# A change to a kernel

A Trainium2 kernel in raw Bass. Each change is traced through the code before it is run; then its result is given, and at the end why.

## The inputs

From the reference program:

~~~python
kernel_name = 'mk_recurrent_d2_jaxref_r8_03f8a8'
~~~

The reference program's inputs, by name, type and shape:

~~~text
L0_attn_x: float32 [8, 512, 128]
L0_attn_Wz: float32 [128, 128]
L0_attn_bz: float32 [128]
L0_attn_Wx: float32 [128, 128]
L0_attn_bx: float32 [128]
L0_attn_WB: float32 [128, 16]
L0_attn_bB: float32 [16]
L0_attn_WC: float32 [128, 16]
L0_attn_bC: float32 [16]
L0_attn_Wdt: float32 [128, 128]
L0_attn_bdt: float32 [128]
L0_attn_A_log: float32 [128, 16]
L0_attn_Wout: float32 [128, 128]
L0_attn_bout: float32 [128]
L0_ffn_router_w: float32 [8, 128]
L0_ffn_w1_w: float32 [8, 512, 128]
L0_ffn_w1_b: float32 [8, 512]
L0_ffn_w2_w: float32 [8, 128, 512]
L0_ffn_w2_b: float32 [8, 128]
L0_ffn_wg_w: float32 [8, 512, 128]
L0_ffn_wg_b: float32 [8, 512]
L1_attn_WQ: float32 [128, 128]
L1_attn_WK: float32 [128, 128]
L1_attn_WV: float32 [128, 128]
L1_ffn_w_ln1: float32 [128]
L1_ffn_Wq: float32 [128, 1024]
L1_ffn_Wkva: float32 [128, 48]
L1_ffn_Wkvb: float32 [16, 512]
L1_ffn_Wo: float32 [1024, 128]
L1_ffn_w_ln2: float32 [128]
L1_ffn_Wgate: float32 [128, 8]
L1_ffn_expert_bias: float32 [8]
L1_ffn_Wg: float32 [8, 128, 64]
L1_ffn_Wu: float32 [8, 128, 64]
L1_ffn_Wd: float32 [8, 64, 128]
L1_ffn_sWg: float32 [1, 128, 64]
L1_ffn_sWu: float32 [1, 128, 64]
L1_ffn_sWd: float32 [1, 64, 128]
~~~

## The kernel

This version passes the check below. Parts that the changes do not touch are left out, as marked.

~~~python
from contextlib import ExitStack
import numpy as np
import concourse.bass as bass
from concourse import mybir
ALU = mybir.AluOpType
ACT = mybir.ActivationFunctionType
AX = mybir.AxisListType.X
F32 = mybir.dt.float32
BF16 = mybir.dt.bfloat16
F32R = mybir.dt.float32r
U32 = mybir.dt.uint32
P = 128
B, L = 8, 512
J = L // P
NS = 16
E, FF = 8, 512
FT = FF // P
H, HP = 16, 8
ROPE, LAT = 32, 16
KD = ROPE + LAT + 1
I1 = 64
MT = E * I1 // P
EPS = 1e-5
MASKED = -1e30
T = B * J
NT = T * 2 + E
PASSES = 4
TP = NT // PASSES
XW = 3 * FF
XB = 2 * FF + P
WEIGHTS = [
# ... lines 32 to 36 left out
    ("before", [P, P]), ("ones", [P, P]), ("steps", [P, T]), ("tiles", [P, NT]),
# ... lines 38 to 42 left out
SETUP_ONLY = {"sel_bc", "sel_comb", "mask", "mask_t", "wq_nope_t", "wkvb_t", "wo_nope", "a_log", "bexp"}
LAYER0_ONLY = {"wexp", "before", "steps", "tiles", "router0"}
LATE = {"wexp", "cos", "sin", "wk", "wk_swap", "wq_swap", "wq1", "wk1", "wv1", "wg1", "wu1", "wd1", "ln1", "ln2", "one_row",
        "sel_den", "wlat", "router1", "bias1"}
BROADCAST = {"bout", "bias1"}
def two_layers(nc, x, w, out, xs, ys):
    with ExitStack() as ctx:
        def sb(name, shape, dt=F32):
            return ctx.enter_context(nc.sbuf_tensor(name, shape, dt))
        def sems(names, scope=ctx):
            return [scope.enter_context(nc.semaphore(n)) for n in names.split()]
        def sems_of_stage(names, scope, taken):
            first = setup_rows.num + 1 + len(taken)
            found = [scope.enter_context(nc.semaphore(n, num=first + i)) for i, n in enumerate(names.split())]
            taken += found
            return found
        c = {name: sb("c_" + name, shape) for name, shape in WEIGHTS
             if name not in SETUP_ONLY | LAYER0_ONLY}
        bank = [ctx.enter_context(nc.psum_tensor(f"bank{i}", [P, 2, L], F32)) for i in range(4)]
        def bk(i):
            return bank[i // 2][:, i % 2, :]
# ... lines 64 to 79 left out
        expert_of = only0.enter_context(nc.sbuf_tensor("expert_of", [P, NT], U32))
        bias16 = only0.enter_context(nc.sbuf_tensor("bias16", [3, E * XB], BF16))
        ones16 = only0.enter_context(nc.sbuf_tensor("ones16", [3, P], BF16))
        for name, shape in WEIGHTS:
            if name in LAYER0_ONLY:
                c[name] = only0.enter_context(nc.sbuf_tensor("c_" + name, shape, F32))
        rows_scattered, rows_gathered, late_in = sems("rows_scattered rows_gathered late_in")
        (setup_in, setup_mm, setup_act, setup_dve, setup_done, setup_bias, setup_rows) = sems(
            "setup_in setup_mm setup_act setup_dve setup_done setup_bias setup_rows")
        with ExitStack() as own:
            for name, shape in WEIGHTS:
                if name in SETUP_ONLY:
                    c[name] = own.enter_context(nc.sbuf_tensor("c_" + name, shape, F32))
            bias_part = own.enter_context(nc.sbuf_tensor("bias_part", [P, 3, E * XB // P], BF16))
            bias_rest = own.enter_context(nc.sbuf_tensor("bias_rest", [P, 2, E * XB // P], F32))
            with nc.Block() as block:
                @block.sync
                def _(sp):
                    for name, shape in WEIGHTS:
                        if name not in LATE:
                            src = w[name].partition_broadcast(P) if name in BROADCAST else w[name]
                            sp.dma_start(c[name][:, :], src).then_inc(setup_in, 16)
                    sp.wait_ge(setup_bias, 5)
                    for part in range(3):
                        sp.dma_start(bias16[part:part + 1, :], bias_part[:, part, :]).then_inc(setup_rows, 16)
                    sp.wait_ge(setup_rows, 48)
# ... lines 106 to 142 left out
                def _(act):
                    act.wait_ge(setup_in, 16 * (len(WEIGHTS) - len(LATE)))
                    nc.scalar.activation(neg_a[:], c["a_log"][:], ACT.Exp).then_inc(setup_act, 1)
                @block.tensor
                def _(pe):
                    pe.wait_ge(setup_in, 16 * (len(WEIGHTS) - len(LATE)))
                    for h in range(H):
                        nc.tensor.matmul(bk(0)[:, h * LAT:(h + 1) * LAT], c["wq_nope_t"][:, h * P:(h + 1) * P],
                                         c["wkvb_t"][:, h * LAT:(h + 1) * LAT], start=True, stop=True)
                    for h in range(H):
                        s, g = h % 4, h // 4
                        last = nc.tensor.matmul(bk(2)[32 * s:32 * s + LAT, g * P:(g + 1) * P],
                                                c["wkvb_t"][:, h * LAT:(h + 1) * LAT],
                                                c["wo_nope"][:, h * P:(h + 1) * P], start=True, stop=True)
                    last.then_inc(setup_mm, 1)
# ... lines 158 to 162 left out
        layer1(nc, sems_of_stage, bk, bank, c, x, ys, out, locals())
def chain_of(eng, sem):
    count = [0]
    def link(ins):
        count[0] += 1
        ins.then_inc(sem, 1)
        eng.wait_ge(sem, count[0])
    return link
def span(taken):
    return range(taken[0].num, taken[0].num + len(taken))
def flat(t):
    return t.rearrange("p a b -> p (a b)")
SCAN_SEMS = ("sc_copied sc_proj sc_dt_parts sc_dt_read sc_bc32 sc_bc16 sc_dt sc_u sc_tanh sc_a sc_spread sc_hc sc_added sc_yz sc_out_psum sc_done "
             "sc_act_chain sc_dve_chain")
def scan_tiles(nc, ctx):
    def sb(name, shape, dt=F32):
        return ctx.enter_context(nc.sbuf_tensor("sc_" + name, shape, dt))
    return dict(
        xn_t=sb("xn_t", [P, L]), relu_dt=sb("relu_dt", [P, L]), log_dt=sb("log_dt", [P, L]), dt=sb("dt", [P, L]),
        bc32=sb("bc32", [96, L]), r1=sb("r1", [96, L]), r2=sb("r2", [96, L]), mid=sb("mid", [96, L], BF16),
        bc16=sb("bc16", [96, L], BF16), z=sb("z", [P, L]), u=sb("u", [P, L]), a_bar=sb("a_bar", [P, 4, L]),
        ub=sb("ub", [P, L]), state=sb("state", [P, L]), hc=sb("hc", [P, 2, L]), y=sb("y", [P, L]), yz=sb("yz", [P, L]),
        rows=sb("rows", [P, J, P]))
class Scan:
    def __init__(self, nc, t, c, bk, s):
        self.nc, self.t, self.c, self.bk, self.s = nc, t, c, bk, s
        self.v = t["scan"]
    def copy_in(self, pool, batch):
        v, s = self.v, self.s
        self.nc.gpsimd.tensor_copy(v["xn_t"][:], self.t["xn_t_all"][:, bass.ds(batch * L, L)]).then_inc(s["sc_copied"], 1)
    def project(self, pe, what):
        mm, v, s, c, bk = self.nc.tensor.matmul, self.v, self.s, self.c, self.bk
        w, o, rows = {"dt": (c["wdt"], 6, P), "bc": (c["wbc"], 7, 96), "x": (c["wx"], 6, P), "z": (c["wz"], 7, P)}[what]
        if what == "dt":
            pe.wait_ge(s["sc_copied"], 1)
        elif what == "x":
            pe.wait_ge(s["sc_dt_read"], 1)
        elif what == "z":
            pe.wait_ge(s["sc_bc32"], 1)
        mm(bk(o)[0:rows, :], w[:], v["xn_t"][:], start=True, stop=True).then_inc(s["sc_proj"], 1)
    def spread(self, pe, n):
        mm, v, s, bk = self.nc.tensor.matmul, self.v, self.s, self.bk
        if n == 0:
            pe.wait_ge(s["sc_bc16"], 1)
            pe.wait_ge(s["sc_u"], 1)
            pe.wait_ge(s["sc_tanh"], 1)
        else:
            pe.wait_ge(s["sc_hc"], n)
        mm(bk(6), self.t["sel_bc"][:, n, :], v["bc16"][:], start=True, stop=True)
        mm(bk(7), self.t["sel_bc"][:, NS + n, :], v["bc16"][:], start=True, stop=True).then_inc(s["sc_spread"], 1)
    def project_out(self, pe):
        mm, v, s = self.nc.tensor.matmul, self.v, self.s
        pe.wait_ge(s["sc_yz"], 1)
        for j in range(J):
            last = mm(self.bk(6)[:, j * P:(j + 1) * P], v["yz"][:, j * P:(j + 1) * P], self.c["wout"][:], start=True, stop=True)
        last.then_inc(s["sc_out_psum"], 1)
    def take_bc(self, act):
        af, v, s = self.nc.scalar.activation, self.v, self.s
        act.wait_ge(s["sc_proj"], 2)
        af(v["bc32"][:], self.bk(7)[0:96, :], ACT.Identity, bias=self.c["bbc"][:]).then_inc(s["sc_act_chain"], 1)
        act.wait_ge(s["sc_act_chain"], 1)
        af(v["bc16"][:], v["bc32"][:], ACT.Copy).then_inc(s["sc_bc32"], 1)
    def take_dt(self, act):
        af, v, s, c = self.nc.scalar.activation, self.v, self.s, self.c
        act.wait_ge(s["sc_proj"], 2)
        af(v["log_dt"][:], self.bk(6), ACT.Abs, bias=c["bdt"][:]).then_inc(s["sc_act_chain"], 1)
        af(v["relu_dt"][:], self.bk(6), ACT.Relu, bias=c["bdt"][:]).then_inc(s["sc_dt_read"], 1)
        act.wait_ge(s["sc_act_chain"], 2)
        af(v["log_dt"][:], v["log_dt"][:], ACT.Exp, scale=-1.0).then_inc(s["sc_act_chain"], 1)
        act.wait_ge(s["sc_proj"], 3)
        af(v["z"][:], self.bk(7), ACT.Tanh, bias=self.t["half_bz"][:], scale=0.5).then_inc(s["sc_tanh"], 1)
    def logarithm(self, act):
        s, v = self.s, self.v
        act.wait_ge(s["sc_act_chain"], 3)
        self.nc.scalar.activation(v["log_dt"][:], v["log_dt"][:], ACT.Ln, bias=1.0).then_inc(s["sc_dt_parts"], 1)
    def decay(self, act, n):
        s, v = self.s, self.v
        if n == 0:
            act.wait_ge(s["sc_dt"], 1)
        if n >= 4:
            act.wait_ge(s["sc_hc"], n - 3)
        self.nc.scalar.activation(v["a_bar"][:, n % 4, :], v["dt"][:], ACT.Exp,
                                  scale=self.t["neg_a"][:, n:n + 1]).then_inc(s["sc_a"], 1)
    def add(self, eng, n):
        s, v = self.s, self.v
        eng.wait_ge(s["sc_hc"], n + 1)
        if n == 0:
            eng.tensor_copy(v["y"][:], v["hc"][:, 0, :]).then_inc(s["sc_added"], 1)
        else:
            eng.wait_ge(s["sc_added"], n)
            eng.tensor_tensor(v["y"][:], v["y"][:], v["hc"][:, n % 2, :], ALU.add).then_inc(s["sc_added"], 1)
    def split_bc(self, dve):
        ve, v, s = self.nc.vector, self.v, self.s
        self.link = link = chain_of(dve, s["sc_dve_chain"])
        dve.wait_ge(s["sc_bc32"], 1)
        link(ve.tensor_tensor(v["r1"][:], v["bc32"][:], v["bc16"][:], ALU.subtract))
        ve.tensor_copy(v["bc16"][32:64, :], v["r1"][32:64, :])
        link(ve.tensor_copy(v["mid"][:], v["r1"][:]))
        link(ve.tensor_tensor(v["r2"][:], v["r1"][:], v["mid"][:], ALU.subtract))
        ve.tensor_copy(v["bc16"][64:96, :], v["r2"][64:96, :]).then_inc(s["sc_bc16"], 1)
    def make_u(self, dve):
        ve, v, s = self.nc.vector, self.v, self.s
        dve.wait_ge(s["sc_dt_parts"], 1)
        ve.tensor_tensor(v["dt"][:], v["relu_dt"][:], v["log_dt"][:], ALU.add).then_inc(s["sc_dt"], 1)
        dve.wait_ge(s["sc_proj"], 4)
        dve.wait_ge(s["sc_dt"], 1)
        ve.scalar_tensor_tensor(v["u"][:], self.bk(6), self.c["bx"][:], v["dt"][:], ALU.add, ALU.mult).then_inc(s["sc_u"], 1)
    def step(self, dve, n):
        ve, v, s, link = self.nc.vector, self.v, self.s, self.link
        dve.wait_ge(s["sc_spread"], n + 1)
        if n == 0:
            dve.wait_ge(s["sc_u"], 1)
        link(ve.tensor_tensor(v["ub"][:], v["u"][:], self.bk(6), ALU.mult))
        dve.wait_ge(s["sc_a"], n + 1)
        if n >= 1:
            dve.wait_ge(s["sc_hc"], n)
        link(ve.tensor_tensor_scan(v["state"][:], v["a_bar"][:, n % 4, :], v["ub"][:], 0.0, ALU.mult, ALU.add))
        if n >= 2:
            dve.wait_ge(s["sc_added"], n - 1)
        ve.tensor_tensor(v["hc"][:, n % 2, :], v["state"][:], self.bk(7), ALU.mult).then_inc(s["sc_hc"], 1)
    def gate(self, dve):
        dve.wait_ge(self.s["sc_added"], NS)
        v = self.v
        self.nc.vector.scalar_tensor_tensor(v["yz"][:], v["z"][:], 1.0, v["y"][:], ALU.add, ALU.mult).then_inc(self.s["sc_yz"], 1)
    def finish(self, dve):
        dve.wait_ge(self.s["sc_out_psum"], 1)
        self.nc.vector.scalar_tensor_tensor(self.v["rows"][:], self.bk(6).rearrange("p (j d) -> p j d", j=J), 0.5,
                                            self.c["bout"][:].unsqueeze(1).to_broadcast([P, J, P]),
                                            ALU.mult, ALU.add).then_inc(self.s["sc_done"], 1)
        dve.wait_ge(self.s["sc_done"], 1)
def route(nc, sems_of_stage, bk, c, x, xs, t):
    xn_t_all, eps = t["xn_t_all"], t["eps"]
    taken = []
    with ExitStack() as own:
        def sb(name, shape, dt=F32):
            return own.enter_context(nc.sbuf_tensor(name, shape, dt))
# ... lines 299 to 325 left out
        with nc.Block() as block:
            @block.sync
            def _(sp):
                for b in range(B):
                    sp.dma_start(rows_all[:, b * J:(b + 1) * J, :], x_v[b]).then_inc(x_landed[b], 16)
                sp.wait_ge(s["zeroed"], 1)
                fill = xs.rearrange("(q p r) d -> q p (r d)", q=8, p=P)
                for q in range(8):
                    sp.dma_start(fill[q], zeros[:]).then_inc(s["filled"], 16)
                for name, _ in WEIGHTS:
                    if name in LATE:
                        src = t["w"][name].partition_broadcast(P) if name in BROADCAST else t["w"][name]
                        sp.dma_start(c[name][:, :], src).then_inc(t["late_in"], 16)
                sp.wait_ge(t["late_in"], 16 * len(LATE))
# ... lines 340 to 382 left out
            @block.gpsimd
            def _(pool):
                nc.gpsimd.memset(zeros[:], 0.0).then_inc(s["zeroed"], 1)
                pool.wait_ge(s["xnt_ready"], 1)
                scan.copy_in(pool, 0)
                pool.wait_ge(s["filled"], 16 * 8)
                pool.wait_ge(s["slots_ready"], 1)
                for i in range(T):
                    for k in range(2):
                        nc.gpsimd.indirect_dma_start(
                            out=xs, out_offset=bass.IndirectOffsetOnAxis(ap=t["slot2"][:, k, i:i + 1], axis=0),
                            in_=rows_all[:, i, :], in_offset=None).then_inc(scattered, 16)
                pool.wait_ge(scattered, 16 * 2 * T)
            @block.vector
            def _(dve):
# ... lines 398 to 420 left out
                for k in range(2):
                    link(v.scalar_tensor_tensor(chosen[:], rank[:], float(k), prob[:], ALU.is_equal, ALU.mult))
                    link(v.tensor_reduce(t["gate2"][:, k, 0:T].unsqueeze(2), chosen[:], AX, ALU.add))
                v.tensor_scalar(picked[:], rank[:], 1.5, None, ALU.is_lt).then_inc(s["picked_ready"], 1)
                dve.wait_ge(s["counts_psum"], 1)
                counts = bk(0)[:, 0:T * E].rearrange("p (i e) -> p e i", e=E)
# ... lines 427 to 464 left out
def experts0(nc, sems_of_stage, bk, c, xs, ys, t):
    wexp, bias16, ones16, expert_of = c["wexp"], t["bias16"], t["ones16"], t["expert_of"]
    taken = []
    with ExitStack() as own:
        def sb(name, shape, dt=F32):
            return own.enter_context(nc.sbuf_tensor(name, shape, dt))
# ... lines 471 to 478 left out
        with nc.Fori(0, PASSES) as b:
            with nc.Block() as block:
                @block.sync
                def _(sp):
                    half = TP // 2
                    for h, sem in enumerate(("rows_in", "rows2_in")):
                        rows = xs[bass.ds(b * (TP * P) + h * (half * P), half * P)]
                        sp.dma_start(xrow[:, h * half:(h + 1) * half, :], rows.rearrange("(m p) d -> p m d", p=P)).then_inc(s[sem], 16)
                    for h in range(2):
                        sp.wait_ge(s["yrow_ready"], (h + 1) * half)
                        rows = ys[bass.ds(b * (TP * P) + h * (half * P), half * P)]
                        sp.dma_start(rows.rearrange("(m p) d -> p m d", p=P), yrow[:, h * half:(h + 1) * half, :]).then_inc(s["y_out"], 16)
                    sp.wait_ge(s["y_out"], 32)
                @block.tensor
# ... lines 493 to 495 left out
                    def turn_rows(m):
                        if m == 0:
                            pe.wait_ge(s["rows_in"], 16)
                        if m == TP // 2:
                            pe.wait_ge(s["rows2_in"], 16)
                        if m >= 1:
                            pe.wait_ge(s["xcol_ready"], m)
                        nc.tensor.transpose(bk(6)[:, 0:P], xrow[:, m, :], c["ident"][:]).then_inc(s["xcol_psum"], 1)
                    def up(m):
                        pair = 2 * (m % 2)
                        experts[m] = pe.value_load(expert_of[0:1, bass.ds(b * TP + m, 1)], min_val=0, max_val=E - 1)
                        if m >= 2:
                            pe.wait_ge(s["hid_ready"], m - 1)
                        pe.wait_ge(s["xcol_ready"], m + 1)
                        for half, sem in ((0, "gate_psum"), (1, "up_psum")):
                            mm(bk(pair + half), ones16[:], bias16[:, bass.ds(experts[m] * XB + half * FF, FF)], start=True, stop=False)
                            mm(bk(pair + half), xcol[:, m % 3, :], wexp[:, bass.ds(experts[m] * XW + half * FF, FF)],
                               start=False, stop=True).then_inc(s[sem], 1)
                    def turn_hidden(m):
                        pe.wait_ge(s["hid_ready"], m + 1)
                        if m >= 2:
                            pe.wait_ge(s["hid_t_ready"], m - 1)
                        for f in range(FT):
                            last = nc.tensor.transpose(bk(4 + m % 2)[:, f * P:(f + 1) * P], hid[:, m % 2, f * P:(f + 1) * P], c["ident"][:])
                        last.then_inc(s["hid_t_psum"], 1)
                    def down(m):
                        pe.wait_ge(s["hid_t_ready"], m + 1)
                        if m >= 1:
                            pe.wait_ge(s["yrow_ready"], m)
                        mm(bk(7)[:, 0:P], ones16[:], bias16[:, bass.ds(experts[m] * XB + 2 * FF, P)], start=True, stop=False)
                        for f in range(FT):
                            last = mm(bk(7)[:, 0:P], hid_t[:, m % 2, f * P:(f + 1) * P],
                                      wexp[:, bass.ds(experts[m] * XW + (2 * FF + f * P), P)], start=False, stop=(f == FT - 1))
                        last.then_inc(s["down_psum"], 1)
# ... lines 530 to 543 left out
                    def take_rows(m):
                        act.wait_ge(s["xcol_psum"], m + 1)
                        if m >= 3:
                            act.wait_ge(s["up_psum"], m - 2)
                        af(xcol[:, m % 3, :], bk(6)[:, 0:P], ACT.Copy).then_inc(s["xcol_ready"], 1)
# ... lines 549 to 564 left out
                def _(dve):
                    v = nc.vector
                    for m in range(TP + 2):
                        if m < TP:
                            dve.wait_ge(s["up_psum"], m + 1)
                            dve.wait_ge(s["gel_ready"], m + 1)
                            if m >= 2:
                                dve.wait_ge(s["hid_t_psum"], m - 1)
                            v.tensor_tensor(hid[:, m % 2, :], bk(1 + 2 * (m % 2)), gel[:, m % 2, :], ALU.mult).then_inc(s["hid_ready"], 1)
                        if m >= 2:
                            dve.wait_ge(s["down_psum"], m - 1)
                            v.tensor_copy(yrow[:, m - 2, :], bk(7)[:, 0:P]).then_inc(s["yrow_ready"], 1)
            nc.all_engine_barrier(sems_to_clear=span(taken))
def top_two(v, dve, link, t, s, normalise):
    prob, small, gates, rank, cmp_a, cmp_b, c = (t[k] for k in "prob small gates rank cmp_a cmp_b c".split())
    n = prob.shape[1]
    def over(col):
        return small[:, :, col:col + 1].to_broadcast([P, n, E])
    link(v.tensor_reduce(small[:, :, 0:1], prob[:], AX, ALU.max))
    v.tensor_tensor(prob[:], prob[:], over(0), ALU.subtract).then_inc(s["shifted"], 1)
    dve.wait_ge(s["exp_ready"], 1)
    link(v.tensor_reduce(small[:, :, 1:2], prob[:], AX, ALU.add))
    link(v.reciprocal(small[:, :, 2:3], small[:, :, 1:2]))
    link(v.tensor_tensor(prob[:], prob[:], over(2), ALU.mult))
    other = prob[:].unsqueeze(2).to_broadcast([P, n, E, E])
# ... lines 590 to 603 left out
def layer1(nc, sems_of_stage, bk, bank, c, x, ys, out, t):
    vaug, wvo = t["vaug"], t["wvo"]
    taken = []
    with ExitStack() as own:
        def sb(name, shape, dt=F32):
            return own.enter_context(nc.sbuf_tensor(name, shape, dt))
# ... lines 610 to 655 left out
        q_stack = sb("q_stack", [P, 4, 2, L], F32R)
# ... lines 657 to 665 left out
        silu_g = [p1_t[:, 2, :], p1_t[:, 3, :]]
        rows_gathered = t["rows_gathered"]
        names = ("x_in xt_ready slot_copied moe0_ready silu0_ready var_ready rstd_ready xn_ready xnt_psum rrms_ready xr_ready xrt_psum "
                 "qkv_psum qk_ready v_ready kproj_psum lat_psum vaug_ready rope_used kk_ready kh_ready k_ready s1_psum max1_ready p1_ready pt_psum "
                 "pt_ready av1_psum s1_ready q_psum q_ready high_ready low_ready max_psum max_used nmt_psum nmt_ready "
                 "st_psum p_ready av_done o_ready den_psum recip_ready wide_ready rec_psum yn_ready att_psum x2_ready ssq_ready rrms2_ready "
                 "xm_ready xmt_psum xmt_ready logits_ready shifted exp_ready gates_ready parts_ready gates_psum gates_t_ready "
                 "g1_psum u1_psum comb_psum silu1_ready hm1_ready hm_ready logits_used moe_psum moe_ready silu_ready out_ready stored dve_chain pool_chain")
        s = dict(zip(names.split(), sems_of_stage(" ".join("l1_" + n for n in names.split()), own, taken)))
        s.update(zip(SCAN_SEMS.split(), sems_of_stage(" ".join("l1_" + n for n in SCAN_SEMS.split()), own, taken)))
        row_in = sems_of_stage(" ".join(f"l1_row_in{p}" for p in range(HP)), own, taken)
        scan = Scan(nc, t, c, bk, s)
        key_groups = (((0, 0),), ((1, 0), (3, 3 * P)), ((2, 0),))
        KG = len(key_groups)
        groups = (((3, 0),), ((2, 0), (0, 3 * P)), ((1, 0),))
        def quad_bank(g):
            return bk(4 + (g + 1) % 2)
        def fetch_x(batch):
            nc.sync.dma_start(xt_next[:], x[bass.ds(batch, 1)].rearrange("o (j p) d -> (o p) j d", p=P)).then_inc(s["x_in"], 16)
        def gather(pool, batch):
            nc.gpsimd.tensor_copy(slot_now[:], t["slot2"][:, :, bass.ds(batch * J, J)])
            nc.gpsimd.tensor_copy(gate_now[:], t["gate2"][:, :, bass.ds(batch * J, J)]).then_inc(s["slot_copied"], 1)
            pool.wait_ge(s["slot_copied"], 1)
            for j in range(J):
                for k in range(2):
                    nc.gpsimd.indirect_dma_start(
                        out=expert_out[:, k, j, :], out_offset=None, in_=ys,
                        in_offset=bass.IndirectOffsetOnAxis(ap=slot_now[:, k, j:j + 1], axis=0)).then_inc(rows_gathered, 16)
        def combine(dve, link, gathered):
            v = nc.vector
            dve.wait_ge(rows_gathered, gathered)
            for j in range(J):
                last = v.tensor_scalar(expert_out[:, 0, j, :], expert_out[:, 0, j, :], gate_now[:, 0, j:j + 1], None, ALU.mult)
            link(last)
            for j in range(J):
                last = v.scalar_tensor_tensor(expert_out[:, 0, j, :], expert_out[:, 1, j, :], gate_now[:, 1, j:j + 1],
                                              expert_out[:, 0, j, :], ALU.mult, ALU.add)
            last.then_inc(s["moe0_ready"], 1)
        def silu0(act):
            act.wait_ge(s["moe0_ready"], 1)
            nc.scalar.activation(grow0, expert_out[:, 0, :, :], ACT.Silu).then_inc(s["silu0_ready"], 1)
        def end_layer0(dve, link):
            v = nc.vector
            dve.wait_ge(s["silu0_ready"], 1)
            link(v.tensor_tensor(grow0, t["scan"]["rows"][:], grow0, ALU.mult))
            dve.wait_ge(s["x_in"], 16)
            link(v.tensor_tensor(xt_next[:], xt_next[:], grow0, ALU.add))
            for j in range(J):
                last = v.bn_stats(stats[:, j, :], xt_next[:, j, :])
            link(last)
            for j in range(J):
                last = v.bn_aggr(mv[:, j, :], stats[:, j, :])
            last.then_inc(s["var_ready"], 1)
        def inverse_roots(pool, link):
            g_ = nc.gpsimd
            pool.wait_ge(s["var_ready"], 1)
            link(g_.tensor_scalar(spread2[:], mv[:, :, 1], EPS, None, ALU.add))
            g_.tensor_tensor(rstd[:], spread2[:], t["minus_half"][:], ALU.pow).then_inc(s["rstd_ready"], 1)
            pool.wait_ge(s["rstd_ready"], 1)
            link(g_.tensor_tensor(spread2[:], rstd[:], rstd[:], ALU.mult))
            link(g_.tensor_tensor(spread2[:], spread2[:], mv[:, :, 1], ALU.mult))
            link(g_.tensor_scalar(spread2[:], spread2[:], EPS, None, ALU.add))
            g_.tensor_tensor(rrms[:], spread2[:], t["minus_half"][:], ALU.pow).then_inc(s["rrms_ready"], 1)
        def norm_rows(dve):
            v = nc.vector
            dve.wait_ge(s["rstd_ready"], 1)
            for j in range(J):
                last = v.tensor_scalar(xn[:, j, :], xt_next[:, j, :], mv[:, j, 0:1], rstd[:, j:j + 1], ALU.subtract, ALU.mult)
            last.then_inc(s["xn_ready"], 1)
            dve.wait_ge(s["xn_ready"], 1)
            dve.wait_ge(s["rrms_ready"], 1)
            v.tensor_tensor(xr[:], xn[:], rrms[:].unsqueeze(2).to_broadcast([P, J, P]), ALU.mult).then_inc(s["xr_ready"], 1)
        def rows_to_t(o_, rows, sem):
            for j in range(J):
                last = nc.tensor.transpose(bk(o_)[:, j * P:(j + 1) * P], rows[:, j, :], c["ident"][:])
            last.then_inc(s[sem], 1)
        def turn_norms(pe):
            pe.wait_ge(s["xn_ready"], 1)
            rows_to_t(7, xn, "xnt_psum")
            pe.wait_ge(s["xr_ready"], 1)
            rows_to_t(6, xr, "xrt_psum")
        def take_norms(act):
            act.wait_ge(s["xnt_psum"], 1)
            nc.scalar.activation(xn_t[:], bk(7), ACT.Copy)
            act.wait_ge(s["xrt_psum"], 1)
            nc.scalar.activation(xr_t[:], bk(6), ACT.Copy, scale=c["ln1"][:])
        with nc.Block() as block:
            @block.sync
            def _(sp):
                fetch_x(0)
            @block.gpsimd
            def _(pool):
                gather(pool, 0)
                inverse_roots(pool, chain_of(pool, s["pool_chain"]))
            @block.vector
            def _(dve):
                link = chain_of(dve, s["dve_chain"])
                combine(dve, link, 16 * 2 * J)
                end_layer0(dve, link)
                norm_rows(dve)
            @block.tensor
            def _(pe):
                turn_norms(pe)
            @block.scalar
            def _(act):
                silu0(act)
                take_norms(act)
        nc.all_engine_barrier(sems_to_clear=span(taken))
        with nc.Fori(0, B) as b:
            with nc.Block() as block:
                @block.sync
                def _(sp):
                    sp.wait_ge(s["xt_ready"], 1)
                    fetch_x(b + 1)
                    def maximum_rows(p):
                        sp.wait_ge(s["nmt_ready"], p + 1)
                        sp.wait_ge(s["low_ready"], p + 1)
                        for parity in range(2):
                            row = 64 * parity + KD - 1
                            sp.dma_start(q_stack[row:row + 1, p % 4, parity, :].bitcast(F32),
                                         neg_max_t[parity:parity + 1, p % 2, :].bitcast(F32)).then_inc(row_in[p], 16)
                    maximum_rows(0)
                    for p in range(HP):
                        if p + 1 < HP:
                            maximum_rows(p + 1)
                    sp.wait_ge(s["out_ready"], 1)
# ... lines 792 to 794 left out
                def _(pe):
# ... lines 796 to 798 left out
                    def keep_warm(bank_no, n):
                        for _ in range(n):
                            mm(bk(bank_no), t["sel_bc"][:, 0, :], t["sel_bc"][:, 0:J, :].rearrange("p a b -> p (a b)"), start=True, stop=True)
# ... lines 802 to 813 left out
                    def query(p):
                        if p <= 1:
                            pe.wait_ge(s["rope_used"], p + 1)
                        else:
                            pe.wait_ge(s["nmt_ready"], p - 1)
                        cols = slice(p * P, (p + 1) * P)
                        mm(bk(0), c["wq"][:, cols], xr_t[:], start=True, stop=True)
                        mm(bk(1), c["wq_swap"][:, cols], xr_t[:], start=True, stop=True).then_inc(s["q_psum"], 1)
                    def maxima(p, g):
                        if g == 0:
# ... lines 824 to 827 left out
                            if p == 0:
                                pe.wait_ge(s["kh_ready"], 1)
                            pe.wait_ge(s["high_ready"], p + 1)
                        for parity in range(2):
                            if g > 0:
                                pe.wait_ge(s["max_used"], 6 * p + 2 * g + parity - 1)
                            for i, at in groups[g]:
                                n = (i + 1) * P
# ... lines 836 to 840 left out
                    def turn_maxima(p):
                        pe.wait_ge(s["max_used"], 6 * (p + 1))
                        for i in range(J):
                            last = tr(bk(0)[0:2, i * P:(i + 1) * P], neg_max[:, p % 2, i, :], ident[:])
                        last.then_inc(s["nmt_psum"], 1)
                    def scores(n):
# ... lines 847 to 861 left out
                        last.then_inc(s["st_psum"], 1)
                    def weigh(n, parity):
                        p, kg = divmod(n, KG)
                        g = p // 2
# ... lines 866 to 877 left out
                    def denominators(g):
                        pe.wait_ge(s["o_ready"], g + 1)
                        for j in range(J):
                            last = mm(quad_bank(g)[:, 4 * j:4 * j + 4], o[:, g, j * P:(j + 1) * P], c["sel_den"][:],
                                      start=True, stop=True)
                        last.then_inc(s["den_psum"], 1)
                    def spread_reciprocals(g):
                        pe.wait_ge(s["wide_ready"], g + 1)
                        for j in range(J):
                            last = tr(quad_bank(g)[:, j * P:(j + 1) * P], rec_wide[:, j, :], ident[:])
                        last.then_inc(s["rec_psum"], 1)
# ... lines 889 to 949 left out
                    for g in range(4):
# ... lines 951 to 953 left out
                        if g == 0:
                            pe.wait_ge(s["p_ready"], KG * HP)
                        for j in range(J):
                            last = mm(bk(j)[:, 0:P], o[:, g, j * P:(j + 1) * P], wvo[:, g, :], start=(g == 0), stop=(g == 3))
# ... lines 958 to 966 left out
                    def up(n):
                        if n >= 3:
                            pe.wait_ge(s["hm1_ready"], n - 2)
                        a_ = 2 * (n % 3)
                        cols = slice(n * P, (n + 1) * P)
                        mm(bk(a_), c["wg1"][:, cols], xm_t[:], start=True, stop=True).then_inc(s["g1_psum"], 1)
                        if n == 2:
                            pe.wait_ge(s["logits_used"], 1)
                        mm(bk(a_ + 1), c["wu1"][:, cols], xm_t[:], start=True, stop=True).then_inc(s["u1_psum"], 1)
# ... lines 976 to 996 left out
                def _(act):
# ... lines 998 to 1004 left out
                    def high_parts(p):
                        act.wait_ge(s["q_ready"], p + 1)
                        if p >= 4:
                            act.wait_ge(s["st_psum"], KG * (p - 3))
                        for parity in range(2):
                            rows = slice(64 * parity, 64 * parity + 64)
                            last = af(q_stack[rows, p % 4, parity, :], q[rows, p % 2, :], ACT.Copy)
                        last.then_inc(s["high_ready"], 1)
                    def take_maxima(p):
                        act.wait_ge(s["nmt_psum"], p + 1)
                        if p >= 2:
                            act.wait_ge(row_in[p - 2], 32)
                        af(neg_max_t[:, p % 2, :], bk(0)[0:2, :], ACT.Copy).then_inc(s["nmt_ready"], 1)
                    def take_quad(g):
                        act.wait_ge(s["av_done"], 2 * KG * (g + 1))
                        af(o[:, g, :], quad_bank(g), ACT.Copy).then_inc(s["o_ready"], 1)
                    def exponentials(n):
                        act.wait_ge(s["st_psum"], n + 1)
                        if n >= 3:
                            act.wait_ge(s["av_done"], n - 2)
                        width = sum(L - kt * P for kt, _ in key_groups[n % KG])
                        af(probs[:, n % 3, :, 0:width], bank[1][:, :, 0:width], ACT.Exp, scale=0.125).then_inc(s["p_ready"], 1)
# ... lines 1027 to 1038 left out
                    for n in range(3):
                        scan.decay(act, n)
                    for p in range(HP):
                        exponentials(KG * p)
                        if p + 2 < HP:
                            high_parts(p + 2)
                        exponentials(KG * p + 1)
                        if p + 1 < HP:
                            take_maxima(p + 1)
                        if p % 2 == 0 and p >= 2:
                            take_quad(p // 2 - 1)
                        if 2 * p + 3 < NS:
# ... lines 1051 to 1069 left out
                    act.wait_ge(s["gates_psum"], 1)
                    af(gates_t[:], bk(4)[0:3 * E, :], ACT.Copy).then_inc(s["gates_t_ready"], 1)
                    act.wait_ge(s["ssq_ready"], 1)
                    act.wait_ge(s["moe_ready"], 1)
                    af(grow[:], x2, ACT.Silu).then_inc(s["silu_ready"], 1)
                    take_norms(act)
                @block.gpsimd
                def _(pool):
                    link = chain_of(pool, s["pool_chain"])
                    g_ = nc.gpsimd
                    scan.copy_in(pool, b + 1)
                    g_.tensor_copy(xt[:], xt_next[:]).then_inc(s["xt_ready"], 1)
                    def queries(p):
                        pool.wait_ge(s["rope_used"], p + 2)
                        if p >= 2:
                            pool.wait_ge(s["low_ready"], p - 1)
                        g_.tensor_tensor(q[:, p % 2, :], qc[:, p % 2, :], qs[:, p % 2, :], ALU.add).then_inc(s["q_ready"], 1)
                    def widen(g):
                        pool.wait_ge(s["recip_ready"], g + 1)
                        if g >= 1:
                            pool.wait_ge(s["rec_psum"], g)
                        g_.tensor_copy(rec_wide[:].rearrange("p j (k r) -> p j k r", k=4),
                                       rec[:].unsqueeze(3).to_broadcast([P, J, 4, 32])).then_inc(s["wide_ready"], 1)
                    queries(0)
                    queries(1)
                    gather(pool, b + 1)
                    queries(2)
                    for p in range(HP):
                        scan.add(pool, 2 * p)
                        if p + 3 < HP:
                            queries(p + 3)
                        if p % 2 == 0 and p >= 2:
                            widen(p // 2 - 1)
                        scan.add(pool, 2 * p + 1)
                    widen(3)
                    pool.wait_ge(s["ssq_ready"], 1)
                    link(g_.tensor_scalar(mean_sq[:], ssq[:], 1.0 / P, EPS, ALU.mult, ALU.add))
                    g_.tensor_tensor(rrms2[:], mean_sq[:], t["minus_half"][:], ALU.pow).then_inc(s["rrms2_ready"], 1)
                    inverse_roots(pool, link)
                @block.vector
                def _(dve):
                    link = chain_of(dve, s["dve_chain"])
                    v = nc.vector
                    dve.wait_ge(s["qkv_psum"], 2)
                    v.tensor_copy(flat(v1[:]), bk(4)).then_inc(s["v_ready"], 1)
                    dve.wait_ge(s["kproj_psum"], 1)
                    v.tensor_tensor(qc[:, 0, :], bk(0), c["cos"][:], ALU.mult)
                    v.scalar_tensor_tensor(qs[:, 0, :], bk(1), c["one_row"][:], c["sin"][:], ALU.add, ALU.mult).then_inc(s["rope_used"], 1)
                    dve.wait_ge(s["rope_used"], 1)
                    v.tensor_tensor(kk[:], qc[:, 0, :], qs[:, 0, :], ALU.add).then_inc(s["kk_ready"], 1)
                    dve.wait_ge(s["lat_psum"], 1)
                    v.tensor_copy(vaug[:, :, 0:LAT], bk(5)[:, 0:J * LAT].rearrange("p (j f) -> p j f", j=J)).then_inc(s["vaug_ready"], 1)
                    def rope(p):
                        dve.wait_ge(s["q_psum"], p + 1)
                        if p >= 2:
                            dve.wait_ge(s["q_ready"], p - 1)
                        v.tensor_tensor(qc[:, p % 2, :], bk(0), c["cos"][:], ALU.mult)
                        v.tensor_tensor(qs[:, p % 2, :], bk(1), c["sin"][:], ALU.mult).then_inc(s["rope_used"], 1)
                    def low_parts(p):
                        dve.wait_ge(s["high_ready"], p + 1)
                        for parity in range(2):
                            rows = slice(64 * parity, 64 * parity + 64)
                            other = slice(64 - 64 * parity, 128 - 64 * parity)
                            last = v.tensor_tensor(q_stack[other, p % 4, parity, :], q[rows, p % 2, :],
                                                   q_stack[rows, p % 4, parity, :].bitcast(F32), ALU.subtract)
                        last.then_inc(s["low_ready"], 1)
                    def reduce_maxima(p, g):
                        if p >= 2 and g == 0:
                            dve.wait_ge(s["nmt_psum"], p - 1)
                        for parity in range(2):
                            dve.wait_ge(s["max_psum"], 6 * p + 2 * g + parity + 1)
                            for i, at in groups[g]:
                                last = v.tensor_reduce(neg_max[:, p % 2, i, parity:parity + 1], bank[0][:, parity, at:at + (i + 1) * P],
                                                       AX, ALU.max, negate=True)
                            last.then_inc(s["max_used"], 1)
                    def reciprocals(g):
                        dve.wait_ge(s["den_psum"], g + 1)
                        if g >= 1:
                            dve.wait_ge(s["wide_ready"], g)
                        v.reciprocal(rec[:], quad_bank(g)[:, 0:4 * J].rearrange("p (j k) -> p j k", j=J)).then_inc(s["recip_ready"], 1)
                    def normalise(g):
                        dve.wait_ge(s["rec_psum"], g + 1)
                        v.tensor_tensor(o[:, g, :], o[:, g, :], quad_bank(g), ALU.mult).then_inc(s["yn_ready"], 1)
                    dve.wait_ge(s["kk_ready"], 1)
                    rope(0)
                    for i in range(J):
                        dve.wait_ge(s["s1_psum"], i + 1)
                        last = v.tensor_reduce(neg_max1[:, i:i + 1], bk(2 + i)[:, 0:(i + 1) * P], AX, ALU.max, negate=True)
                    link(last)
                    v.tensor_scalar(neg_max1[:], neg_max1[:], float(P) ** -0.5, None, ALU.mult).then_inc(s["max1_ready"], 1)
                    rope(1)
                    dve.wait_ge(s["kh_ready"], 1)
                    v.tensor_tensor(k_low[:], kk[:], k_high[:].bitcast(F32), ALU.subtract).then_inc(s["k_ready"], 1)
                    for g in range(3):
                        reduce_maxima(0, g)
                    low_parts(0)
                    scan.split_bc(dve)
                    rope(2)
                    low_parts(1)
                    reduce_maxima(1, 0)
                    dve.wait_ge(s["p1_ready"], J)
                    link(v.reciprocal(rden1[:], den1[:]))
                    dve.wait_ge(s["av1_psum"], 1)
                    v.tensor_tensor(srow[:], bk(4).rearrange("p (j d) -> p j d", j=J),
                                    rden1[:].unsqueeze(2).to_broadcast([P, J, P]), ALU.mult).then_inc(s["s1_ready"], 1)
                    scan.make_u(dve)
                    for p in range(HP):
                        if p % 2 == 0 and p >= 4:
                            normalise(p // 2 - 2)
                        if p + 1 < HP:
                            reduce_maxima(p + 1, 1)
                            reduce_maxima(p + 1, 2)
                        scan.step(dve, 2 * p)
                        if p + 2 < HP:
                            low_parts(p + 2)
                        if p + 3 < HP:
                            rope(p + 3)
                        scan.step(dve, 2 * p + 1)
                        if p % 2 == 0 and p >= 2:
                            reciprocals(p // 2 - 1)
                        if p + 2 < HP:
                            reduce_maxima(p + 2, 0)
                    normalise(2)
                    reciprocals(3)
                    scan.gate(dve)
                    combine(dve, link, (b + 1) * (16 * 2 * J) + 16 * 2 * J)
                    normalise(3)
                    dve.wait_ge(s["att_psum"], 1)
                    for h in range(2):
                        last = v.tensor_tensor(x2[:, 2 * h:2 * h + 2, :], xn[:, 2 * h:2 * h + 2, :], bank[h][:, :, 0:P], ALU.add)
                    last.then_inc(s["x2_ready"], 1)
                    scan.finish(dve)
                    dve.wait_ge(s["x2_ready"], 1)
                    dve.wait_ge(s["rrms2_ready"], 1)
                    v.tensor_tensor(xm, x2, rrms2[:].unsqueeze(2).to_broadcast([P, J, P]), ALU.mult).then_inc(s["xm_ready"], 1)
                    dve.wait_ge(s["logits_ready"], 1)
                    v.tensor_tensor(prob[:], bk(5)[:, 0:J * E].rearrange("p (j e) -> p j e", j=J),
                                    c["bias1"][:].unsqueeze(1).to_broadcast([P, J, E]), ALU.add).then_inc(s["logits_used"], 1)
                    dve.wait_ge(s["logits_used"], 1)
                    top_two(v, dve, link, dict(prob=prob, small=small, rank=rank, gates=gates, cmp_a=cmp_a, cmp_b=cmp_b, c=c),
                            s, normalise=True)
                    dve.wait_ge(s["gates_ready"], 1)
                    link(v.tensor_copy(gate16[:, :, 0:E], gates[:]))
                    v.tensor_copy(gate_parts[:, :, 0:E], gate16[:, :, 0:E])
                    link(v.tensor_tensor(gate_rest[:], gates[:], gate16[:, :, 0:E], ALU.subtract))
                    link(v.tensor_copy(gate16[:, :, E:], gate_rest[:]))
                    v.tensor_copy(gate_parts[:, :, E:2 * E], gate16[:, :, E:])
                    v.tensor_tensor(gate_parts[:, :, 2 * E:], gate_rest[:], gate16[:, :, E:], ALU.subtract).then_inc(s["parts_ready"], 1)
                    for n in range(MT + 1):
                        dve.wait_ge(s["u1_psum"], n + 1)
# ... lines 1220 to 1233 left out
def shape_tables():
    rows = np.arange(P)
    lane = rows % 64
    freq = (1.0 / np.float32(100000.0) ** (np.arange(0, ROPE, 2, dtype=np.float32) / np.float32(ROPE))).astype(np.float32)
    angle = np.outer(np.arange(L, dtype=np.float32), freq).astype(np.float32)
    cos, sin = np.zeros((P, L), np.float32), np.zeros((P, L), np.float32)
    for r in rows:
        if lane[r] < ROPE:
            cos[r] = np.cos(angle[:, lane[r] // 2])
# ... lines 1243 to 1245 left out
        elif lane[r] == KD - 1:
            sin[r] = 1.0
    one_row = (lane == KD - 1).astype(np.float32)[:, None]
    part = np.arange(96) % 32
    sel_bc = part[:, None] == np.arange(32)[None, :]
    lower = np.tile((np.arange(E)[None, :] < np.arange(E)[:, None]).reshape(1, E * E), (P, 1))
    sel_den = rows[:, None] == 32 * np.arange(4)[None, :] + LAT
    tile_col = np.arange(MT * P)
    sel_comb = np.arange(3 * E)[:, None] % E == tile_col[None, :] // I1
    tables = {
        "ident": np.eye(P), "sel_bc": sel_bc, "mask": np.where(rows[None, :] > rows[:, None], MASKED, 0.0),
        "mask_t": np.where(rows[:, None] > rows[None, :], MASKED, 0.0), "cos": cos, "sin": sin, "one_row": one_row,
        "before": rows[:, None] < rows[None, :], "ones": np.ones((P, P)),
        "steps": np.tile(np.arange(T) * P, (P, 1)), "tiles": np.tile(np.arange(NT), (P, 1)),
# ... lines 1260 to 1262 left out
    def column(a):
        return a.reshape(-1, 1)
    def padded(a, width):
        return np.concatenate([a, np.zeros((*a.shape[:-1], width - a.shape[-1]), a.dtype)], axis=-1)
# ... lines 1267 to 1275 left out
    def experts_in(routed, shared):
        r = routed.transpose(1, 0, 2).reshape(P, E * I1)
        return np.concatenate([r, padded(shared[0], P)], axis=1)
# ... lines 1279 to 1300 left out
def kernel(**inputs):
# ... lines 1302 to 1309 left out
    x_ap = nc.dram_tensor("in_x", padded_x.shape, F32, kind="ExternalInput").ap()
    w = {}
    for name, _ in WEIGHTS:
        arrays["in_" + name] = np.ascontiguousarray(given[name])
        w[name] = nc.dram_tensor("in_" + name, given[name].shape, F32, kind="ExternalInput").ap()
    out = nc.dram_tensor("out", x.shape, F32, kind="ExternalOutput").ap()
    xs = nc.dram_tensor("sorted_in", (NT * P, P), F32, kind="Internal").ap()
    ys = nc.dram_tensor("sorted_out", (NT * P, P), F32, kind="Internal").ap()
# ... lines 1318 to 1321 left out
~~~

## The check

Each version is built for the chip and then run in the instruction-level simulator with its race detector on. The run must end, and the outputs must be finite and agree with the reference within bounds. A version can fail by a data race, a semaphore race, a deadlock, NaN or inf, wrong values, a read of memory that it has not written, or a refusal by the build. The simulator fills memory that was never written with NaN and refuses most reads of bytes that still belong to an earlier tile.

## Change 1, to the kernel above

~~~diff
--- before.py
+++ after.py
@@ -735,6 +735,18 @@
             dve.wait_ge(s["xn_ready"], 1)
             dve.wait_ge(s["rrms_ready"], 1)
             v.tensor_tensor(xr[:], xn[:], rrms[:].unsqueeze(2).to_broadcast([P, J, P]), ALU.mult).then_inc(s["xr_ready"], 1)
+        def low_parts(eng, p, link=None):
+            eng.wait_ge(s["high_ready"], p + 1)
+            for parity in range(2):
+                rows = slice(64 * parity, 64 * parity + 64)
+                other = slice(64 - 64 * parity, 128 - 64 * parity)
+                last = eng.tensor_tensor(q_stack[other, p % 4, parity, :], q[rows, p % 2, :],
+                                         q_stack[rows, p % 4, parity, :].bitcast(F32), ALU.subtract)
+                if link and parity == 0:
+                    link(last)
+            last.then_inc(s["low_ready"], 1)
+            if link:
+                eng.wait_ge(s["low_ready"], p + 1)
         def rows_to_t(o_, rows, sem):
             for j in range(J):
                 last = nc.tensor.transpose(bk(o_)[:, j * P:(j + 1) * P], rows[:, j, :], c["ident"][:])
@@ -1094,7 +1106,15 @@
                     queries(1)
                     gather(pool, b + 1)
                     queries(2)
+                    pool.wait_ge(rows_gathered, (b + 1) * (16 * 2 * J) + 16 * 2 * J)
                     for p in range(HP):
+                        if p + 2 < HP:
+                            pool.wait_ge(s["q_ready"], min(p + 3, HP))
+                            if p >= 1:
+                                pool.wait_ge(s["sc_added"], 2 * p)
+                            if p >= 3:
+                                pool.wait_ge(s["wide_ready"], (p - 1) // 2)
+                            low_parts(pool, p + 2, link)
                         scan.add(pool, 2 * p)
                         if p + 3 < HP:
                             queries(p + 3)
@@ -1125,14 +1145,6 @@
                             dve.wait_ge(s["q_ready"], p - 1)
                         v.tensor_tensor(qc[:, p % 2, :], bk(0), c["cos"][:], ALU.mult)
                         v.tensor_tensor(qs[:, p % 2, :], bk(1), c["sin"][:], ALU.mult).then_inc(s["rope_used"], 1)
-                    def low_parts(p):
-                        dve.wait_ge(s["high_ready"], p + 1)
-                        for parity in range(2):
-                            rows = slice(64 * parity, 64 * parity + 64)
-                            other = slice(64 - 64 * parity, 128 - 64 * parity)
-                            last = v.tensor_tensor(q_stack[other, p % 4, parity, :], q[rows, p % 2, :],
-                                                   q_stack[rows, p % 4, parity, :].bitcast(F32), ALU.subtract)
-                        last.then_inc(s["low_ready"], 1)
                     def reduce_maxima(p, g):
                         if p >= 2 and g == 0:
                             dve.wait_ge(s["nmt_psum"], p - 1)
@@ -1162,10 +1174,10 @@
                     v.tensor_tensor(k_low[:], kk[:], k_high[:].bitcast(F32), ALU.subtract).then_inc(s["k_ready"], 1)
                     for g in range(3):
                         reduce_maxima(0, g)
-                    low_parts(0)
+                    low_parts(dve, 0)
                     scan.split_bc(dve)
                     rope(2)
-                    low_parts(1)
+                    low_parts(dve, 1)
                     reduce_maxima(1, 0)
                     dve.wait_ge(s["p1_ready"], J)
                     link(v.reciprocal(rden1[:], den1[:]))
@@ -1180,8 +1192,6 @@
                             reduce_maxima(p + 1, 1)
                             reduce_maxima(p + 1, 2)
                         scan.step(dve, 2 * p)
-                        if p + 2 < HP:
-                            low_parts(p + 2)
                         if p + 3 < HP:
                             rope(p + 3)
                         scan.step(dve, 2 * p + 1)
~~~

### Trace

1. Hunks in the diff's order.
 - Hunk 1: a `low_parts(eng, p, link=None)` at layer1 level. It reads `q[rows, p % 2]` and `q_stack[rows, p % 4, parity]`, writes `q_stack[other, p % 4, parity]`, waits on `high_ready`, and increments `low_ready` and, with a link, `pool_chain`.
 - Hunk 2: the Pool stream waits for `rows_gathered`, then calls `low_parts(pool, p + 2, link)` for p = 0..5 ahead of `scan.add(pool, 2 * p)`, with waits on `q_ready`, `sc_added` and `wide_ready`.
 - Hunk 3: the Vector-local `low_parts` goes.
 - Hunk 4: calls for 0 and 1 become `low_parts(dve, 0)` and `low_parts(dve, 1)`.
 - Hunk 5: the Vector loop loses `low_parts(p + 2)` between `step(2p)` and `rope(p+3)`.

2. Names and operands. `q_stack` is made by `sb("q_stack", [P, 4, 2, L], F32R)` in layer1; `q` is already used by both `high_parts` and `queries`, so it is visible to both. `Scan.add` already calls `eng.tensor_tensor` on the Pool handle. All operands are SBUF, so the PSUM ban on GpSimd does not apply. The two inputs start on the same partition, 0 or 64; the output starts on the other half. The Trainium skill does not say that a Pool `tensor_tensor` with output partitions shifted from the inputs is refused, nor whether Pool may write F32R. This is a residual risk, not a finding.

3. Cross-core hazard. The Trainium skill (GPSIMD engine reference) warns that a Pool instruction reading partitions another core wrote in the preceding Pool instruction needs a semaphore wait. Does each neighbour have one?
 - Before `low_parts`, `pool.wait_ge(s["q_ready"], min(p + 3, HP))`: at p = 0, `queries(0..2)` give 3; at p = 3, `queries(5)` gives 6; at p = 5, `queries(7)` gives 8. Each is reachable and exact.
 - `sc_added >= 2 * p`: p = 1 needs 2, from add(0), add(1); p = 5 needs 10, from add(0..9). Both are met by the Pool's earlier work.
 - `wide_ready >= (p - 1) // 2`: p = 3 gives 1 (`widen(0)` at p = 2), p = 4 gives 1, p = 5 gives 2 (`widen(1)` at p = 4). Never ahead of the Pool's own issue.
 - Parity 0 writes partitions 64..127 of plane 0; parity 1 reads 64..127 of plane 1 and writes 0..63. The planes are disjoint, and `link(last)` waits anyway.
 - After the pair, `eng.wait_ge(s["low_ready"], p + 1)` holds the next add.

4. Chain counts. `link` is made once per body, starting at 0. Six calls give `pool_chain` 1..6. The later `mean_sq` and `inverse_roots` links continue from 7 with the same counter. `all_engine_barrier(sems_to_clear=span(taken))` follows the prologue; the end of the loop body is not shown, but the closure starts each body at 0 just as it did before. Only Pool increments `pool_chain`.

5. `rows_gathered` wait. The prologue gather adds 8 × 16 = 128. In trip b = 0, `gather(pool, 1)` brings it to 256; the wait asks (1)·128 + 128 = 256. Trip b = 7 asks 1152 = 9 · 128. The semaphore comes from `sems`, not from `sems_of_stage`, so the stage clear leaves it alone. It is the value `combine` uses. The gathers need only `slot_copied`, already waited for, so the wait ends.

6. Two engines now increment `low_ready`: Vector for 1 and 2, Pool for 3..8. Could Pool's first increment satisfy `low_ready >= 2` for the sync engine before Vector's second?
 - Pool's first pair waits `high_ready >= 3`, which is `high_parts(2)` on Scalar, in its loop p = 0.
 - Before that loop Scalar runs `scan.decay(act, 0)`, which has `act.wait_ge(s["sc_dt"], 1)`.
 - `sc_dt` is incremented in `make_u`, issued on Vector after `low_parts(dve, 1)`, `reduce_maxima(1, 0)`, a linked `reciprocal` and a wait on it. The Trainium skill describes the Vector queue as strict FIFO, and a new op starts after the pipe of the previous one drains when held. The `low_parts(1)` increment is several ops and a completion wait earlier.
 So value 2 is reached before Pool can add, and from then on only Pool increments. The suspicion closes on `sc_dt`.

7. Data in `q`. `queries(p+3)` overwrites slot (p+1) % 2, with `low_ready >= p + 2`. At p = 0, `queries(3)` writes slot 1 and needs 2, covering Vector's `low_parts(1)`; that call waited for `high_ready >= 2`, so Scalar's read is covered too. At p = 3, `queries(6)` needs 5, which is the Pool's own `low_parts(4)` from trip 2, already waited for. `low_parts(p+2)` reads slot p % 2, untouched by that write.

8. Data in `q_stack`. At call index 4, slot 0 was read by the scores of index 0. `high_parts(4)` waits `st_psum >= KG * 1` = 3, and Pool follows it through `high_ready >= 5`, so the low halves are free too. At index 7, slot 3: `st_psum >= 12`, then `high_ready >= 8`. The row DMA writes row 48 or 112 of the high half, which `low_parts` reads; `sp.wait_ge(s["low_ready"], p + 1)` still puts it afterwards. The waits of `scores` are left out; `row_in` follows `low_ready` on the sync engine in any case.

9. What did Vector lose with its `high_ready` wait? `rope(p+3)` has `q_psum >= p + 4` and `q_ready >= p + 2` for its banks and `qc`/`qs` slot. `reduce_maxima` has `max_psum` and `nmt_psum`. `step` has `sc_spread`, `sc_a`, `sc_hc`, `sc_added`. `reciprocals` and `normalise` have `den_psum`, `wide_ready`, `rec_psum`. `gate` reads `z`, ordered by `sc_tanh` into `spread(0)` and then `sc_spread`. Each printed access has its own wait. The alias behind `x2` is left out; its write follows `att_psum`, after PE's `p_ready >= KG * HP`, hence after all the exponentials and the scores feeding them.

10. Deadlock. Pool trip p blocks on `high_ready >= p + 3`, which follows `exponentials(3p)`. That needs `row_in[p]`: `low_ready >= p + 1` (Pool trip p - 2, or Vector) and `nmt_ready >= p + 1`.
 - `take_maxima(p)` needs `reduce_maxima(p, 1..2)` at the head of Vector trip p - 1. Vector gets there after `step(2p - 3)`, which asks `sc_added >= 2p - 4`; Pool has delivered 2p.
 - For p = 3: `exponentials(9)` needs maxima of index 3, in Vector trip 2, after step(3) asking 2; Pool has given 6.
 - A `normalise` at the head of Vector trip 4 needs `widen(0)`, done in Pool trip 2.
 - The first adds held back by the new call, add(2p), are needed only by `step(2p + 2)`. Vector reaches that after `reduce_maxima(p + 2, 0)`, whose `maxima(p + 2, 0)` already waits `high_ready >= p + 3`. So the new hold asks for nothing that Vector did not already depend on.
 - Last trips p = 6, 7 make no call and match the old stream.
 No cycle appears among the printed lines.

11. Arithmetic is the same subtraction on the same operands, so the values should hold, with the F32R write rounding on Pool as the open point of step 2.

12. Weighing. No fault was found. The riskiest new access is the shared `low_ready`, closed by `act.wait_ge(s["sc_dt"], 1)` ahead of `high_parts(2)`; next is the Pool write of partition-shifted F32R, which no page forbids. The forecast is that the version passes, with a build refusal or a semaphore race as the remaining doubts.

Verdict before the run: it passes the check (chance of passing: 79 in 100).

### Result

The version passed the check.

## Why change 1 passed

A near version failed with a data race:

~~~text
RaceCondition: Serialization hazard (Pool instruction with Q7 core 0 reading SBUF partitions 64-79 then Pool instruction with Q7 core 4 reading SBUF partitions 64-79): the earlier instruction is Pool instruction #104 and engine Pool is only synchronized with Pool instructions through #102 when the current instruction issues; two Q7 cores both reading, or both writing, the same 16 SBUF partitions at the same time can corrupt data and hang the Pool engine (seen on trn2 hardware). Make the Pool engine wait for the earlier instruction's completion before it issues the current one.
Earlier instruction:
[cut]
~~~

From that version to this one:

~~~diff
--- before.py
+++ after.py
@@ -736,5 +736,5 @@
             dve.wait_ge(s["rrms_ready"], 1)
             v.tensor_tensor(xr[:], xn[:], rrms[:].unsqueeze(2).to_broadcast([P, J, P]), ALU.mult).then_inc(s["xr_ready"], 1)
-        def low_parts(eng, p):
+        def low_parts(eng, p, link=None):
             eng.wait_ge(s["high_ready"], p + 1)
             for parity in range(2):
@@ -743,5 +743,9 @@
                 last = eng.tensor_tensor(q_stack[other, p % 4, parity, :], q[rows, p % 2, :],
                                          q_stack[rows, p % 4, parity, :].bitcast(F32), ALU.subtract)
+                if link and parity == 0:
+                    link(last)
             last.then_inc(s["low_ready"], 1)
+            if link:
+                eng.wait_ge(s["low_ready"], p + 1)
         def rows_to_t(o_, rows, sem):
             for j in range(J):
@@ -1106,5 +1110,10 @@
                     for p in range(HP):
                         if p + 2 < HP:
-                            low_parts(pool, p + 2)
+                            pool.wait_ge(s["q_ready"], min(p + 3, HP))
+                            if p >= 1:
+                                pool.wait_ge(s["sc_added"], 2 * p)
+                            if p >= 3:
+                                pool.wait_ge(s["wide_ready"], (p - 1) // 2)
+                            low_parts(pool, p + 2, link)
                         scan.add(pool, 2 * p)
                         if p + 3 < HP:
~~~

In a Pool instruction the Q7 cores are counted from the operand's start partition. The parity 1 half of `low_parts` reads `q[rows, p % 2, :]` from partition 64, so core 0 reads 64-79. A full-height `scan.add` starts at 0, so core 4 reads the same 64-79. Different tensors and intact data dependencies do not help. The message gives the rule: two cores reading, or both writing, the same 16 partitions need a completion wait between them.

The near version called `low_parts(pool, p + 2)` with no such wait. Its message has core 0 on 64-79 in #104, then core 4, with Pool synchronized only through #102. The pair is likely parity 1 followed by `scan.add(pool, 2 * p)`. This version puts `eng.wait_ge(s["low_ready"], p + 1)` there.

The opposite direction, full height followed by a half, is covered by the waits before the call. At p = 3 the Pool work just before is add(4), `queries(5)`, `widen(0)`, add(5); the waits ask `q_ready` 6, `sc_added` 6 and `wide_ready` 1. No run shows that direction without its waits at p = 3 (not run), nor that `link(last)` between the halves is needed. On Vector the moved code had no Q7 cores.

On a chip. No chip run of this version is shown, and a pass in the simulator leaves that open.

The trace in hindsight. Step 3 decided it, with the right waits on both sides, but by a narrower rule: it tests "a Pool instruction reading partitions another core wrote". The reported hazard is two reads of 64-79 by cores 0 and 4, and the step never derives the shift of the core map for start 64. Step 10 is false in "needed only by `step(2p + 2)`": `gate` waits `sc_added` for NS = 16, and the new Pool line waits `sc_added` for 2 * p. The no-cycle finding stands. The result settles step 2's doubt for this build, which accepts the Pool write into F32R with shifted partitions, and step 6's shared `low_ready` in the simulator. Steps 8 and 9 touched left-out lines (`scores`, the alias behind `x2`).

To carry over. When Vector work on a partition range starting above 0 moves to Pool beside full-height Pool instructions, map each operand's Q7 cores from its start partition and check for a completion wait before and after, even where both only read.
